# A change to a kernel

A Trainium2 kernel in Tile. Each change is traced through the code before it is run; then its result is given, and at the end why.

## The inputs

From the reference program:

~~~python
kernel_name = 'mk_gnn_resnorm_d2_gnn_r8_920a73'
~~~

The reference program's inputs, by name, type and shape:

~~~text
x: float32 [6250, 160]
src: int32 [200000]
dst: int32 [200000]
edge_attr_10: float32 [200000, 10]
edge_attr_4: float32 [200000, 4]
node_vec1: float32 [6250, 1]
L0_gnn_W1: float32 [64, 64]
L0_gnn_W2: float32 [32, 64]
L0_gnn_W3: float32 [64, 32]
L0_gnn_W4: float32 [32, 32]
L0_gnn_W5: float32 [32, 32]
L0_gnn_Ws: float32 [64, 64]
L0_gnn_Wv: float32 [32, 32]
L1_gnn_W_si0: float32 [64, 64]
L1_gnn_W_si1: float32 [32, 32]
L1_gnn_W_l1_0: float32 [64, 64]
L1_gnn_W_l1_1: float32 [32, 32]
L1_gnn_W_l2_00: float32 [64, 64]
L1_gnn_W_l2_10: float32 [32, 64]
L1_gnn_W_l2_01: float32 [64, 32]
L1_gnn_W_l2_11: float32 [32, 32]
L1_gnn_W_fc1: float32 [10, 100]
L1_gnn_W_fc2: float32 [100, 192]
~~~

## The kernel

This version passes the check below. Parts that the changes do not touch are left out, as marked.

~~~python
import math
from contextlib import ExitStack
import concourse.bass as bass
import concourse.tile as tile
from concourse import bass_isa, mybir
from concourse.bass import ds
from concourse.masks import make_identity
from concourse._compat import with_exitstack
F32 = mybir.dt.float32
BF16 = mybir.dt.bfloat16
I32 = mybir.dt.int32
AF = mybir.ActivationFunctionType
ALU = mybir.AluOpType
AX = mybir.AxisListType
PSUM = bass.MemoryType.PSUM
P = 128
N = 6250
E = 200000
D = 160
M0, M1 = 64, 32
J = 4
CH = P * J
NCH = -(-E // CH)
NB = -(-N // P)
EPS = 1e-5
UNROLL = 4
C0 = 1.0 / math.sqrt(M0 + M1)
C1 = math.sqrt(3.0 / (M0 + 2 * M1))
INV3 = 1.0 / math.sqrt(3.0)
INV6 = 1.0 / math.sqrt(6.0)
LIN_S = 1.0 / math.sqrt(M0)
LIN_V = 1.0 / math.sqrt(M1)
FC_SCALE = math.sqrt(2.0) / math.sqrt(10.0) / math.sqrt(100.0)
L2_SCALE = 0.5 / math.sqrt(M0 + M1) / math.sqrt(16.0)
W = 32
NW = N + W + 2
HALF = 312
NWIN = HALF + 2 * (NCH - HALF)
WIDTHS = ((3, 32), (128, 16), (208, 24), (HALF, 32), (NCH, 24))
GRING = 8
PREPARE = 8
def closing(b):
    f = math.sqrt(min(1.0, P * (b + 1) / N))
    return min(NCH - 1, math.ceil((E * f + 5.0 * math.sqrt(E * f * (1.0 - f))) / CH) - 1)
def windows(c):
    return (c,) if c < HALF else (HALF + 2 * (c - HALF), HALF + 2 * (c - HALF) + 1)
def width(c):
    return next(w for end, w in WIDTHS if c < end)
@with_exitstack
def gnn_kernel(ctx: ExitStack, tc: tile.TileContext, x, src, dst, ea, sh, avec,
# ... lines 51 to 54 left out
    keep = ctx.enter_context(tc.tile_pool(name="keep", bufs=1))
    rel = keep.tile([P, NCH, J], F32, name="rel")
    srcs = keep.tile([P, NCH, J], I32, name="srcs")
    low = keep.tile([1, NWIN + 1], I32, name="low")
    fits = keep.tile([1, 1], I32, name="fits")
    ident = keep.tile([P, P], F32, name="ident")
    iota = keep.tile([P, W], F32, name="iota")
    early = keep.tile([P, 2, J, D], F32, name="early")
    ahead = {}
    with tc.manual_schedule(), tc.tile_pool(name="ends", bufs=1) as ep:
        dsts = ep.tile([P, NCH, J], I32, name="dsts")
        closed = ep.tile([1, NWIN], F32, name="closed")
        wide = ep.tile([1, NWIN], F32, name="wide")
        def fill(row, chunk, end, value):
            if chunk < end:
                nc.vector.memset(row[:, windows(chunk)[0]:windows(end - 1)[-1] + 1], float(value))
        ends = [-1] + [closing(b) for b in range(NB)]
        for b in range(NB):
            fill(closed, ends[b] + 1, ends[b + 1] + 1, P * b)
        for (end, w), begin in zip(WIDTHS, (0,) + tuple(e for e, _ in WIDTHS)):
            fill(wide, begin, end, w)
        nc.scalar.dma_start(srcs, src)
        nc.sync.dma_start(dsts, dst)
# ... lines 78 to 82 left out
        mm = ep.tile([P, 2, NWIN], F32, name="mm")
        halves = [(slice(64 * h, 64 * h + 64), slice(HALF + h, NWIN, 2), slice(HALF, NCH)) for h in range(2)]
        parts = [(slice(0, P), slice(0, HALF), slice(0, HALF))] + halves
        nc.vector.memset(mm[:, :, HALF:NWIN], -2.0 * N)
        for rows, wins, chunks in parts:
            nc.vector.tensor_reduce(mm[rows, 0, wins], rel[rows, chunks, :], AX.X, ALU.max)
            nc.vector.tensor_reduce(mm[rows, 1, wins], rel[rows, chunks, :], AX.X, ALU.min)
            nc.vector.tensor_scalar(mm[rows, 1, wins], mm[rows, 1, wins], -1.0, None, op0=ALU.mult)
        mx = ep.tile([P, 2, NWIN], F32, name="mx")
        nc.gpsimd.partition_all_reduce(mx.rearrange("p a c -> p (a c)"), mm.rearrange("p a c -> p (a c)"),
                                       P, bass_isa.ReduceOp.max)
        ahead[1] = gathered(nc, early[:, 1], srcs, x, 1)
        nc.vector.memset(low, 0)
        lowf = ep.tile([1, NWIN], F32, name="lowf")
        nc.vector.tensor_scalar(lowf, mx[0:1, 1, :], -1.0, 0.0, op0=ALU.mult, op1=ALU.max)
        nc.vector.tensor_scalar(low[:, 0:NWIN], lowf, float(N), None, op0=ALU.min)
        far = ep.tile([1, 4], F32, name="far")
        span = ep.tile([1, NWIN], F32, name="span")
        nc.vector.tensor_add(span, mx[0:1, 0, :], mx[0:1, 1, :])
        nc.vector.tensor_sub(span, span, wide)
        nc.vector.tensor_reduce(far[:, 0:1], span, AX.X, ALU.max)
        nc.vector.tensor_reduce(far[:, 1:3], mx[0:1, :, :], AX.X, ALU.max)
        nc.vector.tensor_add(closed, closed, mx[0:1, 1, :])
        nc.vector.tensor_reduce(far[:, 3:4], closed, AX.X, ALU.max)
        lim = ep.tile([1, 4], F32, name="lim")
        for i, v in enumerate((0, N + 1, 1, 1)):
            nc.vector.memset(lim[:, i:i + 1], float(v))
        nc.vector.tensor_tensor(far, far, lim, op=ALU.is_lt)
        nc.vector.tensor_reduce(fits, far, AX.X, ALU.min)
        for rows, wins, chunks in parts:
            n = chunks.stop - chunks.start
            nc.vector.tensor_tensor(rel[rows, chunks, :], rel[rows, chunks, :],
                                    mx[rows, 1, wins][:, :, None].to_broadcast([rows.stop - rows.start, n, J]),
                                    op=ALU.add)
    go = nc.values_load(fits[0:1, 0:1], min_val=0, max_val=1,
                        skip_runtime_bounds_check_because="a comparison's result")
    with tc.If(go > 0) as both:
        windowed(tc, x, srcs, rel, low, ident, iota, early, ahead, ea, sh, avec, *weights, out)
    with both.Else():
        general(tc, x, srcs, rel, dst, ea, sh, avec, *weights, out)
def gathered(nc, g, srcs, table, c):
    for j in range(J):
        nc.gpsimd.indirect_dma_start(out=g[:, j, :], out_offset=None, in_=table,
                                     in_offset=bass.IndirectOffsetOnAxis(ap=srcs[:, c, j:j + 1], axis=0))
    return g
@with_exitstack
def windowed(ctx: ExitStack, tc: tile.TileContext, x, srcs, rel, low, ident, iota, early, ahead, ea, sh, avec,
# ... lines 130 to 132 left out
    const = ctx.enter_context(tc.tile_pool(name="const", bufs=1))
    dram = ctx.enter_context(tc.tile_pool(name="dram", bufs=1, space=bass.MemoryType.DRAM))
    ytab = dram.tile([N, D], F32, name="ytab")
    btab = dram.tile([N, D], F32, name="btab")
    acc = const.tile([P, 5, NW], F32, name="acc")
    bank = ctx.enter_context(tc.tile_pool(name="bank", bufs=1, space=PSUM)).tile([P, 512], F32, name="bank")
    ring = const.tile([P, 3, J, 4, W], F32, name="S")
    eps = const.tile([P, 1], F32, name="eps")
    nc.vector.memset(eps, EPS)
    zero = const.tile([P, 5], F32, name="zero")
    nc.vector.memset(zero, 0.0)
    a_sb = const.tile([P, NB], F32, name="a_sb")
    wb = const.tile([P, 5, D], F32, name="wb")
    wn = const.tile([P, 2 * D], F32, name="wn")
    wn2 = const.tile([M1, 2 * D], F32, name="wn2")
    wc = const.tile([P, 5, D], F32, name="wc")
    fc1 = const.tile([P, 100], F32, name="fc1")
    fc2 = const.tile([100, 192], F32, name="fc2")
    def clear(k):
        nc.scalar.activation(acc[:, k, :], zero[:, 0:1].to_broadcast([P, NW]), AF.Copy)
    def prepare(wp, wpp):
# ... lines 154 to 159 left out
        wss = wp.tile([M0, M0], F32, name="wss")
        nc.sync.dma_start(wss, ws)
        wvs = wp.tile([M1, M1], F32, name="wvs")
        nc.sync.dma_start(wvs, wv)
        def product(name, wt, right, scale):
            k, m = wt.shape
            n = right.shape[1]
            ts = wp.tile([k, m], F32, name=name + "_t")
            nc.sync.dma_start(ts, wt)
            pp = wpp.tile([P, D], F32, name="ph")[:m, :n]
            nc.tensor.matmul(pp, ts, right, start=True, stop=True)
            r = wp.tile([m, n], F32, name=name + "_s")
            nc.scalar.activation(r, pp, AF.Copy, scale=scale)
            return r
        p1 = product("p1", w1t, wss, C0 * LIN_S)
        p2 = product("p2", w2t, wss, C0 * INV3 * LIN_S)
        p3 = product("p3", w3t, wvs, C1 * INV3 * LIN_V)
        p4 = product("p4", w4t, wvs, C1 * INV3 * LIN_V)
        p5 = product("p5", w5t, wvs, C1 * INV6 * LIN_V)
        def put(k, block, half, w, vec, sign=1.0):
            g, r = block, k
            cols = slice(0, M0) if vec is None else slice(M0 + M1 * vec, M0 + M1 * (vec + 1))
            nc.vector.tensor_scalar(wb[32 * r:32 * r + 32, g, cols], w[32 * half:32 * half + 32, :],
                                    sign, None, op0=ALU.mult)
        for half in range(2):
            put(0, half, half, p1, None)
            for i in range(3):
                put(i + 1, half, half, p3, i)
        for i in range(3):
# ... lines 189 to 191 left out
            put((i + 1) % 3 + 1, 2 + (i + 2) % 3, 0, p5, i, -1.0)
        for o, (w_0, w_1) in enumerate(((wl10, wl11), (wsi0, wsi1))):
            nc.sync.dma_start(wn[0:M0, o * D:o * D + M0], w_0)
            for i in range(2):
# ... lines 196 to 213 left out
    def sums(layer, table, gp, hp):
        with ExitStack() as s:
            wp = s.enter_context(tc.tile_pool(name=f"w{layer}", bufs=2))
            np_ = s.enter_context(tc.tile_pool(name=f"n{layer}", bufs=2))
            if not layer:
                pn = s.enter_context(tc.tile_pool(name="pn", bufs=1, space=PSUM))
                up = s.enter_context(tc.tile_pool(name="up", bufs=1))
            pa = s.enter_context(tc.tile_pool(name=f"pa{layer}", bufs=3 if layer else 4, space=PSUM))
            if layer:
                xp = s.enter_context(tc.tile_pool(name="xp", bufs=1))
                ph_ = s.enter_context(tc.tile_pool(name="ph", bufs=1, space=PSUM))
                pp = s.enter_context(tc.tile_pool(name="pp", bufs=2, space=PSUM))
            s.enter_context(tc.manual_schedule())
            G, S, SH, ET, H, M, PA, AT, RAW = {}, {}, {}, {}, {}, {}, {}, {}, {}
            def load(c):
                if layer or c not in ahead:
                    G[c] = gathered(nc, gp.tile([P, J, D], F32, name="g"), srcs, table, c)
                else:
                    G[c] = ahead.pop(c)
                if c % 4 == 0 and layer:
                    if c % 8:
                        et = xp.tile([P, 2, CH], F32, name="et")
                    else:
                        et = early.rearrange("p a j d -> p (a j d)")
                        et = et[:, :2 * CH].rearrange("p (s e) -> p s e", s=2)
                    ET[c // 4] = et
                    for i in range(2):
                        if c + 4 <= NCH:
                            nc.sync.dma_start(et[64 * i:64 * i + 10, :, :],
                                              ea[:, c * CH:(c + 4) * CH].rearrange("f (s i e) -> f s i e", s=2, i=2)[:, :, i, :])
                        else:
                            for k in range(c + i, NCH, 2):
                                nc.sync.dma_start(et[64 * i:64 * i + 10, (k - c) // 2, :], ea[:, k * CH:(k + 1) * CH])
                if c == 0:
                    attributes(0)
                if c % 32 == 12:
                    attributes(c // 32 + 1)
            def attributes(b):
                n = min(32, NCH - 32 * b)
                if n <= 0:
                    return
                raw = RAW[b] = hp.tile([P, 512], F32, name="raw", bufs=1)
                if n < 32:
                    nc.vector.memset(raw, 0.0)
                for q in range(4):
                    nc.sync.dma_start(raw[32 * q:32 * q + n, :],
                                      sh[32 * b:32 * b + n, 32 * q:32 * q + 32, :].rearrange("c p f -> c (p f)"))
            def turn(b):
                if b in RAW:
                    SH[b] = hp.tile([P, 16, 32], F32, name="sh")
                    nc.vector.transpose(SH[b], RAW.pop(b).rearrange("r (p f) -> r f p", f=16))
            def onehot(c):
                if c == 0:
                    turn(0)
                if c % 32 == 20:
                    turn(c // 32 + 1)
                w = width(c)
                oh = bank[:, :J * W].rearrange("p (j n) -> p j n", n=W)
                nc.vector.tensor_tensor(oh[:, :, :w], iota[:, None, :w].to_broadcast([P, J, w]),
                                        rel[:, c, :, None].to_broadcast([P, J, w]), op=ALU.is_equal)
                S[c] = ring[:, c % 3]
                attr = SH[c // 32][:, :, c % 32].rearrange("p (j k) -> p j k", j=J)
                nc.vector.tensor_tensor(S[c][:, :, :, :w], oh[:, :, None, :w].to_broadcast([P, J, 4, w]),
                                        attr[:, :, :, None].to_broadcast([P, J, 4, w]), op=ALU.mult)
            def hidden(c):
                if c % 2 == 0:
                    ph = H["p"] = ph_.tile([100, 2, CH], F32, name="ph")
                    for i in range(min(2, NCH - c)):
                        g = 64 * i
                        nc.tensor.matmul(ph[:, i, :], fc1[g:g + 10, :], ET[c // 4][g:g + 10, c % 4 // 2, :],
                                         start=True, stop=True)
                H[c] = wp.tile([100, J, P], F32, name="h")
                nc.scalar.activation(H[c], H["p"][:, c % 2, :].rearrange("f (p j) -> f j p", j=J),
                                     AF.Relu, scale=FC_SCALE)
            def message(c):
                m = M[c] = wp.tile([P, J, 320], F32, name="m")
                h = H.pop(c)
                for q in range(0, J, 2):
                    pw = pp.tile([P, 2, 192], F32, name="pw")
# ... lines 293 to 304 left out
            def matmuls(c):
                one = S.pop(c)
                t = M.pop(c) if layer else G[c]
                n = t.shape[2]
                h = P // len(windows(c))
                PA[c] = [pa.tile([P, n + D], F32, name="ab") for w in windows(c)]
                for j in range(J):
                    for i, ab in enumerate(PA[c]):
                        nc.tensor.matmul(ab[:, :n], one[h * i:h * i + h, j, :, :], t[h * i:h * i + h, j, :],
                                         start=(j == 0), stop=(j == J - 1), skip_group_check=True)
                del G[c]
            def add(c):
                for w, ab in zip(windows(c), PA.pop(c)):
                    if w % 8 == 0:
                        n = min(8, NWIN - w)
                        _, AT[w // 8] = nc.values_load_multi_w_load_instructions(
                            low[0:1, w:w + n], engines=[mybir.EngineType.DVE], min_val=0, max_val=N,
                            skip_runtime_bounds_check_because="clamped on chip")
                    n = D * (layer + 1)
                    tr = ab[:, n:].rearrange("p (b f) -> p b f", f=W)
                    blocks = ab[:, :n].rearrange("p (l b f) -> p l b f", b=5, f=32)
                    if layer:
                        nc.vector.transpose(tr, blocks[:, 1])
                        nc.vector.transpose(tr[0:32], blocks[0:32, 0])
                    else:
                        nc.vector.transpose(tr, blocks[:, 0])
                    v = acc[:, :, ds(AT[w // 8][w % 8], width(c))]
                    nc.vector.tensor_tensor(v, v, tr[:, :, :width(c)], op=ALU.add)
            T = {}
            def rows(b):
                return min(P, N - b * P)
            def projected(name, pool, weights, b):
                r = rows(b)
                po = T[name, b] = pool.tile([P, D], F32, name=name)
                for g in range(5):
                    lhs = acc[:, g, b * P:b * P + r]
                    nc.tensor.matmul(po[:r], lhs, weights[:, g, :], start=(g == 0), stop=(g == 4))
            def deviation(b):
                r = rows(b)
                sd = T["sd", b] = np_.tile([P, 1], F32, name="sd")
                nc.scalar.activation(sd[:r], T["mv", b][:r, 1:2], AF.Sqrt, bias=eps[:r])
            def moments(b, z):
                r = rows(b)
                stats = np_.tile([P, 6], F32, name="stats")
                nc.vector.bn_stats(stats[:r], z[:r])
                mv = T["mv", b] = np_.tile([P, 2], F32, name="mv")
                nc.vector.bn_aggr(mv[:r], stats[:r])
            def normed(name, b):
                r = rows(b)
                rs = np_.tile([P, 1], F32, name="rs")
                nc.vector.reciprocal(rs[:r], T.pop(("sd", b))[:r])
                o = T[name, b] = T.pop(("z", b))
                nc.vector.tensor_scalar(o[:r], o[:r], T.pop(("mv", b))[:r, 0:1], rs[:r],
                                        op0=ALU.subtract, op1=ALU.mult)
            def rows_of(name, table, b):
                k = 2 if layer else 4
                if b % k == 0:
                    n = min(k, N // P - b)
                    some = T[name + "s", b // k] = np_.tile([P, k, D], F32, name=name)
                    if n > 0:
                        nc.sync.dma_start(some[:, :n, :], table[b * P:(b + n) * P, :].rearrange("(t p) d -> p t d", p=P))
                    else:
                        nc.sync.dma_start(some[:rows(b), 0, :], table[b * P:b * P + rows(b), :])
                T[name, b] = T[name + "s", b // k][:, b % k, :]
            def fetch(b):
                rows_of("xt", x, b)
            def project(b):
                projected("ph", pn, wb, b)
            def rectify(b):
                r = rows(b)
                rl = T["rl", b] = np_.tile([P, D], F32, name="rl")
                nc.scalar.activation(rl[:r], T.pop(("ph", b))[:r], AF.Relu)
                nc.scalar.activation(acc[:, :, b * P:b * P + r], zero[:, :, None].to_broadcast([P, 5, r]), AF.Copy)
            def residual(b):
                r = rows(b)
                z = T["z", b] = np_.tile([P, D], F32, name="z")
                nc.vector.scalar_tensor_tensor(z[:r], T.pop(("xt", b))[:r], 2.0, T.pop(("rl", b))[:r],
                                               op0=ALU.mult, op1=ALU.add)
                moments(b, z)
            def turned(b):
                r = rows(b)
                x1 = T["x1", b]
                xp = T["xp", b] = pn.tile([P, 2, P], F32, name="xp")
                nc.tensor.transpose(xp[:, 0, :r], x1[:r, 0:P], ident[:r, :r])
                nc.tensor.transpose(xp[:M1, 1, :r], x1[:r, P:D], ident[:r, :r])
            def kept(b):
                r = rows(b)
                xp = T.pop(("xp", b))
                xT = T["xT", b] = np_.tile([P, 2, P], F32, name="xT")
                nc.scalar.activation(xT[:, 0, :r], xp[:, 0, :r], AF.Copy)
                nc.scalar.activation(xT[:M1, 1, :r], xp[:M1, 1, :r], AF.Copy)
            def linear(b):
                r = rows(b)
                xT = T.pop(("xT", b))
                pl = T["pl", b] = pn.tile([P, 2 * D], F32, name="pl")
                nc.tensor.matmul(pl[:r], xT[:, 0, :r], wn, start=True, stop=False)
                nc.tensor.matmul(pl[:r], xT[:M1, 1, :r], wn2, start=False, stop=True)
            def written(b):
                r = rows(b)
                pl = T.pop(("pl", b))
                y = np_.tile([P, D], F32, name="y")
                nc.scalar.activation(y[:r], pl[:r, 0:D], AF.Copy, scale=a_sb[:r, b:b + 1])
                nc.scalar.dma_start(ytab[b * P:b * P + r, :], y[:r])
                base = np_.tile([P, D], F32, name="base")
                nc.vector.scalar_tensor_tensor(base[:r], pl[:r, D:2 * D], a_sb[:r, b:b + 1], T.pop(("x1", b))[:r],
                                               op0=ALU.mult, op1=ALU.add)
                nc.sync.dma_start(btab[b * P:b * P + r, :], base[:r])
            def fetch_base(b):
                rows_of("base", btab, b)
            def project_last(b):
                r = rows(b)
                po = T["po", b] = bank[:, J * W:J * W + D]
                for g in range(5):
                    lhs = acc[:, g, b * P:b * P + r]
                    nc.tensor.matmul(po[:r], lhs, wc[:, g, :], start=(g == 0), stop=(g == 4))
            def residual_last(b):
                r = rows(b)
                z = T["z", b] = np_.tile([P, D], F32, name="z")
                nc.vector.scalar_tensor_tensor(z[:r], T.pop(("po", b))[:r], a_sb[:r, b:b + 1],
                                               T.pop(("base", b))[:r], op0=ALU.mult, op1=ALU.add)
                moments(b, z)
            def sent(b):
                normed("o", b)
                nc.sync.dma_start(out[b * P:b * P + rows(b), :], T.pop(("o", b))[:rows(b)])
            if layer:
                stages = [(load, 0), (onehot, 1), (hidden, 1), (add, 4), (message, 2), (matmuls, 3)]
                parts = [(fetch_base, 3), (project_last, 5), (residual_last, 6), (deviation, 7), (sent, 8)]
            else:
                stages = [(load, 0), (onehot, 1), (add, lambda c: 5 if c < HALF else 3), (matmuls, 2)]
                parts = [(fetch, 4), (project, 6), (rectify, 7), (residual, 8), (deviation, 9),
                         (lambda b: normed("x1", b), 10), (turned, 11), (kept, 12), (linear, 13), (written, 14)]
            for t in range(NCH + 15):
                for f, lag in stages:
                    for c in range(max(0, t - 5), min(NCH, t + 1)):
                        if t - c == (lag(c) if callable(lag) else lag):
                            f(c)
                for f, lag in parts:
                    for b in range(NB):
                        if closing(b) == t - lag:
                            f(b)
                if not layer and t < 5:
                    clear(t)
                if not layer and t == PREPARE:
                    prepare(up, pn)
    with tc.tile_pool(name="g", bufs=GRING) as gp, tc.tile_pool(name="sh", bufs=2) as hp:
        sums(0, x, gp, hp)
        sums(1, ytab, gp, hp)
@with_exitstack
def general(ctx: ExitStack, tc: tile.TileContext, x, srcs, rel, dst, ea, sh, avec,
# ... lines 454 to 456 left out
    const = ctx.enter_context(tc.tile_pool(name="any_const", bufs=1))
    dram = ctx.enter_context(tc.tile_pool(name="any_dram", bufs=1, space=bass.MemoryType.DRAM))
    ytab = dram.tile([N, D], F32, name="ytab")
    dsts = rel.bitcast(I32)
    nc.sync.dma_start(dsts, dst)
    a_sb = const.tile([P, NB], F32, name="a_sb")
    nc.sync.dma_start(a_sb, avec)
    ident = const.tile([P, P], F32, name="ident")
    make_identity(nc, ident)
    iota = const.tile([P, P], F32, name="iota")
    nc.gpsimd.iota(iota, pattern=[[1, P]], base=0, channel_multiplier=0,
                   allow_small_or_imprecise_dtypes=True)
    blk = const.tile([P, NB], F32, name="blk")
    nc.gpsimd.iota(blk, pattern=[[P, NB]], base=0, channel_multiplier=0,
                   allow_small_or_imprecise_dtypes=True)
    zl = const.tile([P, P], BF16, name="zl")
    nc.vector.memset(zl, 0.0)
    zr = const.tile([P, 512], BF16, name="zr")
    nc.vector.memset(zr, 0.0)
    eps = const.tile([P, 1], F32, name="eps")
    nc.vector.memset(eps, EPS)
    bnd = const.tile([1, 2, NB], I32, name="bnd")
    with tc.tile_pool(name="any_rng", bufs=1) as rp, tc.tile_pool(name="any_rngp", bufs=1, space=PSUM) as rpp:
        dstf = rp.tile([P, NCH, J], F32, name="dstf")
        nc.vector.tensor_copy(dstf, dsts)
        mm = rp.tile([P, 2, NCH], F32, name="mm")
        nc.vector.tensor_reduce(mm[:, 0, :], dstf, AX.X, ALU.max)
        nc.vector.tensor_reduce(mm[:, 1, :], dstf, AX.X, ALU.min)
        nc.vector.tensor_scalar(mm[:, 1, :], mm[:, 1, :], -1.0, None, op0=ALU.mult)
        mx = rp.tile([P, 2, NCH], F32, name="mx")
        nc.gpsimd.partition_all_reduce(mx.rearrange("p a c -> p (a c)"), mm.rearrange("p a c -> p (a c)"),
                                       P, bass_isa.ReduceOp.max)
        ends = rp.tile([P, 2], F32, name="ends")
        nc.gpsimd.iota(ends[:, 0:1], pattern=[[0, 1]], base=0, channel_multiplier=P,
                       allow_small_or_imprecise_dtypes=True)
        nc.vector.tensor_scalar(ends[:, 1:2], ends[:, 0:1], -1.0, float(-P), op0=ALU.mult, op1=ALU.add)
        cs = rp.tile([P, 2, NCH], F32, name="cs")
        nc.gpsimd.iota(cs[:, 0, :], pattern=[[1, NCH]], base=1, channel_multiplier=0,
                       allow_small_or_imprecise_dtypes=True)
        nc.vector.tensor_scalar(cs[:, 1, :], cs[:, 0, :], -1.0, float(NCH + 1), op0=ALU.mult, op1=ALU.add)
        t = rp.tile([P, NCH], F32, name="t")
        nc.vector.tensor_scalar(t, mx[:, 1, :], ends[:, 1:2], None, op0=ALU.is_gt)
        touch = rp.tile([P, NCH], F32, name="touch")
        nc.vector.scalar_tensor_tensor(touch, mx[:, 0, :], ends[:, 0:1], t, op0=ALU.is_ge, op1=ALU.mult)
        nc.vector.tensor_mul(cs, cs, touch[:, None, :].to_broadcast([P, 2, NCH]))
        far = rp.tile([P, 2], F32, name="far")
        nc.vector.tensor_reduce(far, cs, AX.X, ALU.max)
        st = rp.tile([P, 2], F32, name="st")
        nc.vector.tensor_scalar(st[:, 0:1], far[:, 1:2], -1.0, float(NCH), op0=ALU.mult, op1=ALU.add)
        nc.vector.tensor_sub(st[:, 1:2], far[:, 0:1], st[:, 0:1])
        nc.vector.tensor_scalar(st[:, 1:2], st[:, 1:2], 0.0, None, op0=ALU.max)
        nc.vector.tensor_scalar(st[:, 0:1], st[:, 0:1], float(NCH - 1), None, op0=ALU.min)
        for i in range(2):
            pt = rpp.tile([1, P], F32, name="pt")
            nc.tensor.transpose(pt, st[:, i:i + 1], ident)
            nc.vector.tensor_copy(bnd[:, i, :], pt[:, :NB])
    wb = const.tile([P, 5, D], F32, name="wb")
    nc.vector.memset(wb, 0.0)
    wn = const.tile([P, 2 * D], F32, name="wn")
    nc.vector.memset(wn, 0.0)
    wn2 = const.tile([M1, 2 * D], F32, name="wn2")
    nc.vector.memset(wn2, 0.0)
    wc = const.tile([P, 4, D], F32, name="wc")
    nc.vector.memset(wc, 0.0)
    fc1 = const.tile([10, 100], F32, name="fc1")
    nc.scalar.dma_start(fc1, wfc1)
    fc2 = const.tile([100, 192], F32, name="fc2")
    nc.scalar.dma_start(fc2, wfc2)
    with tc.tile_pool(name="any_wp", bufs=1) as wp, tc.tile_pool(name="any_wpp", bufs=2, space=PSUM) as wpp:
        wss = wp.tile([M0, M0], F32, name="wss")
        nc.sync.dma_start(wss, ws)
        wvs = wp.tile([M1, M1], F32, name="wvs")
        nc.sync.dma_start(wvs, wv)
        def product(name, wt, right, scale):
            k, m = wt.shape
            n = right.shape[1]
            ts = wp.tile([k, m], F32, name=name + "_t")
            nc.sync.dma_start(ts, wt)
            pp = wpp.tile([m, n], F32, name="pp")
            nc.tensor.matmul(pp, ts, right, start=True, stop=True)
            r = wp.tile([m, n], F32, name=name + "_s")
            nc.scalar.activation(r, pp, AF.Copy, scale=scale)
            return r
        p1 = product("p1", w1t, wss, C0 * LIN_S)
        p2 = product("p2", w2t, wss, C0 * INV3 * LIN_S)
        p3 = product("p3", w3t, wvs, C1 * INV3 * LIN_V)
        p4 = product("p4", w4t, wvs, C1 * INV3 * LIN_V)
        p5 = product("p5", w5t, wvs, C1 * INV6 * LIN_V)
        def put(k, block, half, w, vec, sign=1.0):
            g, r = divmod(5 * k + block, 4)
            cols = slice(0, M0) if vec is None else slice(M0 + M1 * vec, M0 + M1 * (vec + 1))
            nc.vector.tensor_scalar(wb[32 * r:32 * r + 32, g, cols], w[32 * half:32 * half + 32, :],
                                    sign, None, op0=ALU.mult)
        for half in range(2):
            put(0, half, half, p1, None)
            for i in range(3):
                put(i + 1, half, half, p3, i)
        for i in range(3):
# ... lines 555 to 557 left out
            put((i + 1) % 3 + 1, 2 + (i + 2) % 3, 0, p5, i, -1.0)
        for o, (w_0, w_1) in enumerate(((wl10, wl11), (wsi0, wsi1))):
            nc.sync.dma_start(wn[0:M0, o * D:o * D + M0], w_0)
            for i in range(2):
# ... lines 562 to 567 left out
        def place(block, half, w, vec):
            g, r = divmod(block, 4)
            cols = slice(0, M0) if vec is None else slice(M0 + M1 * vec, M0 + M1 * (vec + 1))
            nc.scalar.dma_start(wc[32 * r:32 * r + 32, g, cols], w[32 * half:32 * half + 32, :])
        for half in range(2):
            place(half, half, w00, None)
            for i, blocks in enumerate(((6, 7), (8, 10), (11, 12))):
                place(blocks[half], half, w01, i)
        for i, block in enumerate((5, 9, 13)):
            place(2 + i, 0, w11, i)
            place(block, 0, w10, None)
        for g in range(4):
            rows = P if g < 3 else M0
            nc.vector.tensor_scalar(wc[:rows, g, :], wc[:rows, g, :], L2_SCALE, None, op0=ALU.mult)
        for block in (5, 9, 13):
# ... lines 583 to 585 left out
    base = const.tile([P, NB, D], F32, name="base")
    def sums(layer, table, acc):
        width = acc.shape[2]
        banks = -(-width // 512)
        with ExitStack() as s:
            pipe_pool = s.enter_context(tc.tile_pool(name=f"any_pipe{layer}", bufs=1))
            work = s.enter_context(tc.tile_pool(name=f"any_work{layer}", bufs=3))
            ps_acc = s.enter_context(tc.tile_pool(name=f"any_psa{layer}", bufs=1, space=PSUM))
            ps_w = s.enter_context(tc.tile_pool(name=f"any_psw{layer}", bufs=2, space=PSUM)) if layer else None
            with tc.For_i(0, NB, 1) as b:
# ... lines 596 to 599 left out
                ids = work.tile([P, P], F32, name="ids", bufs=1)
                first = work.tile([P, 1], F32, name="first", bufs=1)
                nc.vector.tensor_copy(first, blk[:, ds(b, 1)])
                nc.vector.tensor_scalar(ids, iota, first, None, op0=ALU.add)
                ps = ps_acc.tile([P, banks, 512], F32, name="ps")
                for k in range(banks):
                    nc.tensor.matmul(ps[:, k, :], zl, zr, start=True, stop=False, skip_group_check=True)
                def chunk(i):
                    return nc.s_assert_within(lo + i, 0, NCH - 1,
                                              skip_runtime_bounds_check_because="lo + n is at most NCH")
                def load(pipe, i):
                    c = chunk(i)
                    idx = pipe.intermediate_tile([P, J], I32, name="idx")
                    nc.gpsimd.tensor_copy(idx, srcs[:, ds(c, 1), :].rearrange("p a j -> p (a j)"))
                    g = [pipe.intermediate_tile([P, D], F32, name=f"g{j}") for j in range(J)]
                    for j in range(J):
                        nc.gpsimd.indirect_dma_start(
                            out=g[j], out_offset=None, in_=table,
                            in_offset=bass.IndirectOffsetOnAxis(ap=idx[:, j:j + 1], axis=0))
                    s4 = pipe.intermediate_tile([P, J, 4], F32, name="s4")
                    nc.sync.dma_start(s4.rearrange("p j k -> p (j k)"),
                                      sh[ds(c, 1), :, :].rearrange("c p f -> p (c f)"))
                    r = (idx, s4, *g)
                    if layer:
                        et = pipe.intermediate_tile([10, CH], F32, name="et")
                        nc.sync.dma_start(et, ea[:, ds(c * CH, CH)])
                        r = (et,) + r
                    return r
                def compute(pipe, i, r):
                    c = chunk(i)
                    if layer:
                        et, *r = r
                    idx, s4, *g = r
                    df = work.tile([P, J], F32, name="df")
                    nc.vector.tensor_copy(df, dsts[:, ds(c, 1), :].rearrange("p a j -> p (a j)"))
                    if layer:
                        ph = ps_w.tile([100, CH], F32, name="ph")
                        nc.tensor.matmul(ph, fc1, et, start=True, stop=True)
                        h = work.tile([100, CH], F32, name="h", bufs=2)
                        nc.scalar.activation(h, ph, AF.Relu, scale=FC_SCALE)
                        hv = h.rearrange("f (p j) -> f j p", j=J)
                    for j in range(J):
                        oh = work.tile([P, P], F32, name="oh")
                        nc.vector.tensor_scalar(oh, ids, df[:, j:j + 1], None, op0=ALU.is_equal)
                        os = work.tile([P, 4, P], F32, name="os")
# ... lines 645 to 648 left out
                        if layer:
                            pw = ps_w.tile([P, 192], F32, name="pw")
                            nc.tensor.matmul(pw, hv[:, j, :], fc2, start=True, stop=True)
                            m = messages(pw, g[j], work)
                            parts = [m[:, 0:160],
                                     m[:, 160:384].rearrange("p (a f) -> p a f", f=32)[:, 0:5:2, :],
                                     m[:, 224:320],
                                     m[:, 160:384].rearrange("p (a f) -> p a f", f=32)[:, 2:7:2, :]]
                            outs = [ps[:, 0, 0:160]] + [ps[:, 0, 160 + 96 * k:256 + 96 * k] for k in range(3)]
                        else:
                            parts = [g[j]] * 4
                            outs = [ps[:, k // 2, (k % 2) * D:(k % 2) * D + D] for k in range(4)]
                        for k in range(4):
                            nc.tensor.matmul(outs[k], os[:, k, :], parts[k], start=False, stop=False,
                                             skip_group_check=True)
                tc.For_i_pipelined([load, compute], 0, n, pool=pipe_pool, unroll=UNROLL)
# ... lines 665 to 671 left out
    def messages(pw, y, work):
        m = work.tile([P, 384], F32, name="m")
        blocks = m[:, 160:384].rearrange("p (a f) -> p a f", f=32)
        y1 = y[:, M0:].rearrange("p (d u) -> p d u", d=3)
        nc.vector.tensor_mul(m[:, 0:64], pw[:, 0:64], y[:, 0:64])
        nc.vector.tensor_mul(m[:, 64:160].rearrange("p (d u) -> p d u", d=3), y1,
                             pw[:, None, 128:160].to_broadcast([P, 3, 32]))
        nc.vector.tensor_mul(blocks[:, 2:5:2, :], pw[:, 64:128].rearrange("p (a f) -> p a f", a=2),
                             y[:, 0:64].rearrange("p (a f) -> p a f", a=2))
        nc.vector.tensor_mul(blocks[:, 0:7:3, :], y1, pw[:, None, 160:192].to_broadcast([P, 3, 32]))
        return m
    def norm(o, z, rows, pool):
        stats = pool.tile([P, 6], F32, name="stats")
        nc.vector.bn_stats(stats[:rows], z)
        mv = pool.tile([P, 2], F32, name="mv")
        nc.vector.bn_aggr(mv[:rows], stats[:rows])
        sd = pool.tile([P, 1], F32, name="sd")
        nc.scalar.activation(sd[:rows], mv[:rows, 1:2], AF.Sqrt, bias=eps[:rows])
        rs = pool.tile([P, 1], F32, name="rs")
        nc.vector.reciprocal(rs[:rows], sd[:rows])
        nc.vector.tensor_scalar(o, z, mv[:rows, 0:1], rs[:rows], op0=ALU.subtract, op1=ALU.mult)
    with tc.tile_pool(name="any_acc0p", bufs=1) as ap0:
        acc = ap0.tile([P, NB, 4 * D], F32, name="acc0")
        sums(0, x, acc)
        with tc.tile_pool(name="any_n0", bufs=3) as np_, tc.tile_pool(name="any_n0t", bufs=1, space=PSUM) as pt, \
                tc.tile_pool(name="any_n0m", bufs=2, space=PSUM) as pm:
            for b in range(NB):
                r = min(P, N - b * P)
                xt = np_.tile([P, D], F32, name="xt")
                nc.sync.dma_start(xt[:r], x[b * P:b * P + r, :])
                tp = pt.tile([P, 5, P], F32, name="tp")
                for g in range(5):
                    nc.tensor.transpose(tp[:, g, :], acc[:, b, g * P:(g + 1) * P], ident)
                at = np_.tile([P, 5, P], F32, name="at")
                nc.vector.tensor_copy(at[:, 0:2, :], tp[:, 0:2, :])
                nc.scalar.activation(at[:, 2:5, :], tp[:, 2:5, :], AF.Copy)
                ph = pm.tile([P, D], F32, name="ph")
                for g in range(5):
                    nc.tensor.matmul(ph, at[:, g, :], wb[:, g, :], start=(g == 0), stop=(g == 4))
                rl = np_.tile([P, D], F32, name="rl")
                nc.scalar.activation(rl, ph, AF.Relu)
                z = np_.tile([P, D], F32, name="z")
                nc.vector.scalar_tensor_tensor(z[:r], xt[:r], 2.0, rl[:r], op0=ALU.mult, op1=ALU.add)
                x1 = np_.tile([P, D], F32, name="x1")
                norm(x1[:r], z[:r], r, np_)
                xp = pt.tile([P, 2, P], F32, name="xp")
                nc.tensor.transpose(xp[:, 0, :r], x1[:r, 0:P], ident[:r, :r])
                nc.tensor.transpose(xp[:M1, 1, :r], x1[:r, P:D], ident[:r, :r])
                xT = np_.tile([P, 2, P], F32, name="xT")
                nc.scalar.activation(xT[:, 0, :r], xp[:, 0, :r], AF.Copy)
                nc.vector.tensor_copy(xT[:M1, 1, :r], xp[:M1, 1, :r])
                pl = pm.tile([P, 2 * D], F32, name="pl")
                nc.tensor.matmul(pl[:r], xT[:, 0, :r], wn, start=True, stop=False)
                nc.tensor.matmul(pl[:r], xT[:M1, 1, :r], wn2, start=False, stop=True)
                y = np_.tile([P, D], F32, name="y")
# ... lines 727 to 730 left out
    with tc.tile_pool(name="any_acc1p", bufs=1) as ap1:
        acc = ap1.tile([P, NB, 448], F32, name="acc1")
        sums(1, ytab, acc)
        with tc.tile_pool(name="any_n1", bufs=3) as np_, tc.tile_pool(name="any_n1t", bufs=2, space=PSUM) as pt, \
                tc.tile_pool(name="any_n1m", bufs=2, space=PSUM) as pm:
            for b in range(NB):
                r = min(P, N - b * P)
                tp = pt.tile([P, 4, P], F32, name="tp")
                at = np_.tile([P, 4, P], F32, name="at")
# ... lines 740 to 745 left out
                po = pm.tile([P, D], F32, name="po")
# ... lines 747 to 749 left out
                z = np_.tile([P, D], F32, name="z")
                nc.vector.scalar_tensor_tensor(z[:r], po[:r], a_sb[:r, b:b + 1], base[:r, b, :],
                                               op0=ALU.mult, op1=ALU.add)
                o = np_.tile([P, D], F32, name="o")
                norm(o[:r], z[:r], r, np_)
                nc.sync.dma_start(out[b * P:b * P + r, :], o[:r])
def kernel(**inputs):
# ... lines 757 to 760 left out
    ep = NCH * CH
    def by_component(v):
        return np.concatenate([v[:, :M0], v[:, M0:].reshape(N, M1, 3).transpose(0, 2, 1).reshape(N, 3 * M1)], 1)
    def padded(v, rows, value=0):
        return np.concatenate([v, np.full((rows - v.shape[0],) + v.shape[1:], value, v.dtype)], 0)
    def ends(v, value):
        return padded(v, ep, value).reshape(NCH, P, J).transpose(1, 0, 2)
    arrays = {
# ... lines 769 to 777 left out
    for name, key in (("ws", "L0_gnn_Ws"), ("wv", "L0_gnn_Wv"), ("wsi0", "L1_gnn_W_si0"), ("wsi1", "L1_gnn_W_si1"),
                      ("wl10", "L1_gnn_W_l1_0"), ("wl11", "L1_gnn_W_l1_1"), ("w00", "L1_gnn_W_l2_00"),
                      ("w10", "L1_gnn_W_l2_10"), ("w01", "L1_gnn_W_l2_01"), ("w11", "L1_gnn_W_l2_11"),
                      ("wfc1", "L1_gnn_W_fc1"), ("wfc2", "L1_gnn_W_fc2")):
# ... lines 782 to 784 left out
    args = [nc.dram_tensor(f"in_{k}", v.shape, mybir.dt.from_np(v.dtype), kind="ExternalInput").ap()
            for k, v in arrays.items()]
    args.append(nc.dram_tensor("out_0", (N, D), F32, kind="ExternalOutput").ap())
# ... lines 788 to 793 left out
~~~

## The check

Each version is built for the chip and then run in the instruction-level simulator with its race detector on. The run must end, and the outputs must be finite and agree with the reference within bounds. A version can fail by a data race, a semaphore race, a deadlock, NaN or inf, wrong values, a read of memory that it has not written, or a refusal by the build. The simulator fills memory that was never written with NaN and refuses most reads of bytes that still belong to an earlier tile. Tile gives a tile its slot at its first write; tiles of one tag take their slots in the order in which the code first writes them, while other ready work may be reordered; a deadlock over slots is found when the kernel is built.

## Change 1, to the kernel above

~~~diff
--- before.py
+++ after.py
@@ -39,9 +39,37 @@
 WIDTHS = ((3, 32), (128, 16), (208, 24), (HALF, 32), (NCH, 24))
 GRING = 8
 PREPARE = 8
+def expected(node, sign):
+    f = math.sqrt(min(1.0, node / N))
+    return (E * f + sign * 5.0 * math.sqrt(E * f * (1.0 - f))) / CH
+def opening(b):
+    return max(0, math.floor(expected(P * b, -1.0)))
 def closing(b):
-    f = math.sqrt(min(1.0, P * (b + 1) / N))
-    return min(NCH - 1, math.ceil((E * f + 5.0 * math.sqrt(E * f * (1.0 - f))) / CH) - 1)
+    return min(NCH - 1, math.ceil(expected(P * (b + 1), 1.0)) - 1)
+def interleaved():
+    units, groups = HALF // 8, list(range(HALF, NCH, 4))
+    order = []
+    for u in range(units):
+        order += range(8 * u, 8 * u + 8)
+        while len(groups) > 3 and (17 - (len(groups) - 3) + 1) * units <= (u + 1) * 18:
+            order += range(groups[0], min(groups.pop(0) + 4, NCH))
+    for g in groups:
+        order += range(g, min(g + 4, NCH))
+    return order
+ORDER = interleaved()
+POS = {c: i for i, c in enumerate(ORDER)}
+LATE = next(b for b in range(NB) if opening(b) >= HALF)
+def closings():
+    last = -3
+    at = {}
+    for i, b in sorted((max(POS[c] for c in range(opening(b), closing(b) + 1)), b) for b in range(NB)):
+        last = at[b] = max(i, last + 3)
+    return at
+CLOSE = closings()
+def floor_of(c):
+    done = [b for b in range(NB) if CLOSE[b] < POS[c]]
+    near = [b for b in done if (b >= LATE) == (c >= HALF)] or [b for b in done if b < LATE]
+    return P * (max(near) + 1) if near else 0
 def windows(c):
     return (c,) if c < HALF else (HALF + 2 * (c - HALF), HALF + 2 * (c - HALF) + 1)
 def width(c):
@@ -68,9 +96,11 @@
         def fill(row, chunk, end, value):
             if chunk < end:
                 nc.vector.memset(row[:, windows(chunk)[0]:windows(end - 1)[-1] + 1], float(value))
-        ends = [-1] + [closing(b) for b in range(NB)]
-        for b in range(NB):
-            fill(closed, ends[b] + 1, ends[b + 1] + 1, P * b)
+        begin = 0
+        for c in range(1, NCH + 1):
+            if c == NCH or floor_of(c) != floor_of(begin):
+                fill(closed, begin, c, floor_of(begin))
+                begin = c
         for (end, w), begin in zip(WIDTHS, (0,) + tuple(e for e, _ in WIDTHS)):
             fill(wide, begin, end, w)
         nc.scalar.dma_start(srcs, src)
@@ -96,16 +126,17 @@
         lowf = ep.tile([1, NWIN], F32, name="lowf")
         nc.vector.tensor_scalar(lowf, mx[0:1, 1, :], -1.0, 0.0, op0=ALU.mult, op1=ALU.max)
         nc.vector.tensor_scalar(low[:, 0:NWIN], lowf, float(N), None, op0=ALU.min)
-        far = ep.tile([1, 4], F32, name="far")
+        far = ep.tile([1, 5], F32, name="far")
         span = ep.tile([1, NWIN], F32, name="span")
         nc.vector.tensor_add(span, mx[0:1, 0, :], mx[0:1, 1, :])
         nc.vector.tensor_sub(span, span, wide)
         nc.vector.tensor_reduce(far[:, 0:1], span, AX.X, ALU.max)
-        nc.vector.tensor_reduce(far[:, 1:3], mx[0:1, :, :], AX.X, ALU.max)
+        for i, row in enumerate((mx[0:1, 0, 0:HALF], mx[0:1, 0, HALF:NWIN], mx[0:1, 1, :])):
+            nc.vector.tensor_reduce(far[:, i + 1:i + 2], row, AX.X, ALU.max)
         nc.vector.tensor_add(closed, closed, mx[0:1, 1, :])
-        nc.vector.tensor_reduce(far[:, 3:4], closed, AX.X, ALU.max)
-        lim = ep.tile([1, 4], F32, name="lim")
-        for i, v in enumerate((0, N + 1, 1, 1)):
+        nc.vector.tensor_reduce(far[:, 4:5], closed, AX.X, ALU.max)
+        lim = ep.tile([1, 5], F32, name="lim")
+        for i, v in enumerate((0, P * LATE, N + 1, 1, 1)):
             nc.vector.memset(lim[:, i:i + 1], float(v))
         nc.vector.tensor_tensor(far, far, lim, op=ALU.is_lt)
         nc.vector.tensor_reduce(fits, far, AX.X, ALU.min)
@@ -231,7 +262,7 @@
                 else:
                     G[c] = ahead.pop(c)
                 if c % 4 == 0 and layer:
-                    if c % 8:
+                    if POS[c] % 8 >= 4:
                         et = xp.tile([P, 2, CH], F32, name="et")
                     else:
                         et = early.rearrange("p a j d -> p (a j d)")
@@ -244,35 +275,36 @@
                         else:
                             for k in range(c + i, NCH, 2):
                                 nc.sync.dma_start(et[64 * i:64 * i + 10, (k - c) // 2, :], ea[:, k * CH:(k + 1) * CH])
-                if c == 0:
-                    attributes(0)
-                if c % 32 == 12:
-                    attributes(c // 32 + 1)
-            def attributes(b):
-                n = min(32, NCH - 32 * b)
-                if n <= 0:
-                    return
-                raw = RAW[b] = hp.tile([P, 512], F32, name="raw", bufs=1)
+                for first, n in GROUPS:
+                    if fetched[first] == POS[c]:
+                        attributes(first, n)
+            GROUPS = sorted(((a, min(32, end - a)) for begin, end in ((0, HALF), (HALF, NCH))
+                             for a in range(begin, end, 32)), key=lambda g: POS[g[0]])
+            fetched, last = {}, -2
+            for first, n in GROUPS:
+                fetched[first] = max(0, POS[first] - 8, last + 2)
+                last = POS[first]
+            def group(c):
+                return c - (c - (c >= HALF) * HALF) % 32
+            def attributes(first, n):
+                raw = RAW[first] = hp.tile([P, 512], F32, name="raw")
                 if n < 32:
                     nc.vector.memset(raw, 0.0)
                 for q in range(4):
                     nc.sync.dma_start(raw[32 * q:32 * q + n, :],
-                                      sh[32 * b:32 * b + n, 32 * q:32 * q + 32, :].rearrange("c p f -> c (p f)"))
-            def turn(b):
-                if b in RAW:
-                    SH[b] = hp.tile([P, 16, 32], F32, name="sh")
-                    nc.vector.transpose(SH[b], RAW.pop(b).rearrange("r (p f) -> r f p", f=16))
+                                      sh[first:first + n, 32 * q:32 * q + 32, :].rearrange("c p f -> c (p f)"))
+            def turn(first):
+                sht = SH[first] = hp.tile([P, 16, 32], F32, name="sh1" if first >= HALF else "sh0")
+                nc.vector.transpose(sht, RAW.pop(first).rearrange("r (p f) -> r f p", f=16))
             def onehot(c):
-                if c == 0:
-                    turn(0)
-                if c % 32 == 20:
-                    turn(c // 32 + 1)
+                if group(c) == c:
+                    turn(c)
                 w = width(c)
                 oh = bank[:, :J * W].rearrange("p (j n) -> p j n", n=W)
                 nc.vector.tensor_tensor(oh[:, :, :w], iota[:, None, :w].to_broadcast([P, J, w]),
                                         rel[:, c, :, None].to_broadcast([P, J, w]), op=ALU.is_equal)
-                S[c] = ring[:, c % 3]
-                attr = SH[c // 32][:, :, c % 32].rearrange("p (j k) -> p j k", j=J)
+                S[c] = ring[:, POS[c] % 3]
+                attr = SH[group(c)][:, :, c - group(c)].rearrange("p (j k) -> p j k", j=J)
                 nc.vector.tensor_tensor(S[c][:, :, :, :w], oh[:, :, None, :w].to_broadcast([P, J, 4, w]),
                                         attr[:, :, :, None].to_broadcast([P, J, 4, w]), op=ALU.mult)
             def hidden(c):
@@ -357,15 +389,8 @@
                 nc.vector.tensor_scalar(o[:r], o[:r], T.pop(("mv", b))[:r, 0:1], rs[:r],
                                         op0=ALU.subtract, op1=ALU.mult)
             def rows_of(name, table, b):
-                k = 2 if layer else 4
-                if b % k == 0:
-                    n = min(k, N // P - b)
-                    some = T[name + "s", b // k] = np_.tile([P, k, D], F32, name=name)
-                    if n > 0:
-                        nc.sync.dma_start(some[:, :n, :], table[b * P:(b + n) * P, :].rearrange("(t p) d -> p t d", p=P))
-                    else:
-                        nc.sync.dma_start(some[:rows(b), 0, :], table[b * P:b * P + rows(b), :])
-                T[name, b] = T[name + "s", b // k][:, b % k, :]
+                t = T[name, b] = np_.tile([P, D], F32, name=name)
+                nc.sync.dma_start(t[:rows(b)], table[b * P:b * P + rows(b), :])
             def fetch(b):
                 rows_of("xt", x, b)
             def project(b):
@@ -430,23 +455,22 @@
                 stages = [(load, 0), (onehot, 1), (hidden, 1), (add, 4), (message, 2), (matmuls, 3)]
                 parts = [(fetch_base, 3), (project_last, 5), (residual_last, 6), (deviation, 7), (sent, 8)]
             else:
-                stages = [(load, 0), (onehot, 1), (add, lambda c: 5 if c < HALF else 3), (matmuls, 2)]
+                stages = [(load, 0), (onehot, 1), (add, 3), (matmuls, 2)]
                 parts = [(fetch, 4), (project, 6), (rectify, 7), (residual, 8), (deviation, 9),
                          (lambda b: normed("x1", b), 10), (turned, 11), (kept, 12), (linear, 13), (written, 14)]
-            for t in range(NCH + 15):
+            for t in range(max(CLOSE.values()) + 16):
                 for f, lag in stages:
-                    for c in range(max(0, t - 5), min(NCH, t + 1)):
-                        if t - c == (lag(c) if callable(lag) else lag):
-                            f(c)
+                    if 0 <= t - lag < NCH:
+                        f(ORDER[t - lag])
                 for f, lag in parts:
                     for b in range(NB):
-                        if closing(b) == t - lag:
+                        if CLOSE[b] == t - lag:
                             f(b)
                 if not layer and t < 5:
                     clear(t)
                 if not layer and t == PREPARE:
                     prepare(up, pn)
-    with tc.tile_pool(name="g", bufs=GRING) as gp, tc.tile_pool(name="sh", bufs=2) as hp:
+    with tc.tile_pool(name="g", bufs=GRING) as gp, tc.tile_pool(name="sh", bufs=1) as hp:
         sums(0, x, gp, hp)
         sums(1, ytab, gp, hp)
 @with_exitstack
~~~

### Trace

1. Diff by hunk.
 - Helpers: `ORDER`/`POS` (processing order), `LATE`, `CLOSE` (per-block closing time), `floor_of`.
 - `closed` is filled from `floor_of`.
 - `far`/`lim` go from 4 to 5 columns, with a separate bound for windows 0..HALF.
 - `et` alternates by `POS[c] % 8`.
 - `attributes`/`turn` are keyed by group start; tags `raw`, `sh0`, `sh1`, in a pool whose `bufs` goes from 2 to 1.
 - `ring` slot becomes `POS[c] % 3`.
 - `rows_of` uses one [P, D] tile per block.
 - Layer 0 `add` lag becomes 3.
 - The main loop runs over `ORDER` and `CLOSE`.

2. `ORDER`. NCH = 391, so `units` = 39 and `groups` = 312, 316, ..., 388 (20). The k-th group goes in after unit ceil(39k/18): after 3, 5, 7, 9, 11, 13, 16, ..., 37 for k = 17. Three groups remain for the end. Thus POS[312] = 24, POS[32] = 36, POS[311] = 379, and chunks 380..390 sit at 380..390. Every chunk occurs once, and each run starts at a multiple of 4.

3. Window registers. `if w % 8 == 0` loads eight lows. An early unit is 8 windows. A late group is 4 chunks, hence 8 windows starting at 312, 320, ...; the last starts at 464 with n = 6. Runs are never split, so `AT[w // 8]` is always loaded by the first chunk of its own run. Closed.

4. `et`. Group starts have POS 0, 4, 8, ...; buffers alternate between `early` and `xp`. A group at p is read by `hidden` at p+1 and p+3 (pairs), and its buffer is reloaded at p+8. Group 388 takes the else branch: 388 and 390 for i = 0, 389 for i = 1. `hidden(390)` reads only i = 0. Nothing unwritten is read.

5. Attribute groups. Group starts in POS order: 0, 24 (312), 36, 76, 116, 156, 192 (344), 196 (160), 236, 272, 312, 352 (288), 360 (376). `fetched`: 0, 16, 28, ..., 184, max(188, 194) = 194, ..., 344, max(352, 354) = 354. Each is at most its POS, and `turn` comes at POS+1. The preceding `turn` is at last+1, before the next `raw` at last+2, so one `raw` slot suffices. `sh0` is rewritten only after the last `onehot` of the preceding early group, and `sh1` likewise for late groups; both sit in program order on VectorE. Short groups (24 and 15 rows) have `memset(raw, 0.0)` first. Closed.

6. `ring`. Chunks 0, 1, 2 hold POS 0, 1, 2 at width 32, so all three slots are written in full before narrower widths leave old columns. `add` uses only `tr[:, :, :width(c)]`. Finite leftovers never reach `acc`.

7. PSUM `ab`. At each t, `add(t-3)` precedes `matmuls(t-2)` in layer 0, and `add(t-4)` precedes `matmuls(t-3)` in layer 1. At most two tiles are alive when the next chunk asks, and the older chunk's are consumed first; 4 and 3 slots suffice.

8. Do closed blocks receive later sums? `LATE`: opening(b) >= 312 needs a node near 4032, so b = 32, and `far[:, 1]` demands early chunks below 4096. Within each half, POS rises with c, so a chunk after CLOSE[b] is beyond closing(b). `closed` plus minus-the-minimum below 1 checks min >= floor on chip; otherwise `general` runs. Window columns reaching a late block from an early chunk add zeros, since no one-hot matches. `add` ends at CLOSE+3 (layer 0) and CLOSE+4 (layer 1), before projection at +6 and +5. Values hold.

9. `far`: three reductions of [1, 312], [1, 158] and [1, 470] into columns 1..3, span in 0, closed in 4; `lim` fills all five. The operands are SBUF rows at partition 0, legal on VectorE.

10. Lifetimes in the block pipeline, with `np_` at `bufs=2`. `xt` lives from +4 to +8 and, at spacing 3, the third fetch is at +10; closed. `base` in layer 1 lives from +3 to +6; the second fetch is at +6 and finds the other slot. `rl`, `mv`, `xT` live one or two steps. PSUM `ph`, `xp`, `pl` live one step each.

11. Tag `z` in layer 0: `residual` writes it at +8, `normed` renames it by `o = T[name, b] = T.pop(("z", b))`, and `written` at +14 reads it through `T.pop(("x1", b))[:r]`. That is a life of 6 steps with two slots. Does a third `z` come within 6 steps? `closings` permits 3 and 3: `last = at[b] = max(i, last + 3)`.

12. Actual tail numbers:
 - Block 29: closing 307, POS 375.
 - Block 30: opening 304, closing 313, so its maximum POS is that of 311, 379.
 - Block 31: 309..317, also 379.
 - Blocks 46, 47, 48: closings 383, 387, 390, at the same POS.
 CLOSE becomes 375 (if not pushed), 379, 382, 385, 388, 391 for 29, 30, 31, 46, 47, 48.

13. Run t = 393. Block 46: 385 + 8 = 393, `residual(46)`. Block 30: 379 + 14 = 393, `written(30)`. The loop is `for f, lag in parts`, and `residual` stands before `written`. So the code first-writes `z(46)` while `z(30)` and `z(31)` hold both slots; `z(30)` is released only after the `base` operation of `written(30)`, issued later on VectorE. Both are `nc.vector.scalar_tensor_tensor`, and the Trainium skill gives VectorE a strict FIFO queue. A wait placed before `z(46)` blocks the very operation that would end it. The same recurs at 31/47 (t = 396) and 46/48 (t = 399).

14. Would the old code have met this? Its tail closings are 371, 375, 379, 383, 387, 390: sums of two gaps of 8, 8, 8, 7, so the third `z` came at least one step after `written`. The new spacing of 3 removes that step.

15. Can the scheduler move `written(30)` ahead? `s.enter_context(tc.manual_schedule())` encloses these stages, and the stage order (`add` before `matmuls`) suggests code order is meant to stand. If ready work may still be reordered there, `base(30)` has its `pl(30)` from t = 392 and could go first. That is the one opening left.

16. Weighing. Indices, attribute groups, windows and values hold. The only fault found is the `z` slot cycle at t = 393, certain if code order stands under `manual_schedule`, and discovered at the build. The forecast is a deadlock over the two `z` slots, with the scheduler's freedom as the remaining doubt.

Verdict before the run: it deadlocks (chance of passing: 27 in 100).

### Result

The version deadlocked.

~~~text
DeadlockException: Deadlock detected!
Tile z_12264 (needed by I-12265, InstTensorScalarPtr from kernel.py::406) is waiting for a slot of tag 'z' (without tag= or offset=, a tile's tag is its name) of pool 'n0' (bufs=2); all of that tag's slots are held by z_12065, z_12186.
If the tiles on a line above must be live at the same time, raise bufs= for their tag or give some of them another tag.
  line 812, in kernel: with tile.TileContext(nc) as tc:
~~~

## Trying a fix

Steps 11 to 13 found this cycle, but name wrong early blocks. Recounted, LATE is 40: `CLOSE` is 379, 382, 385 for blocks 38, 39, 47. So z_12065 and z_12186 are blocks 38 and 39; z_12264 is block 47, requested at t = 393 before `written(38)`.

~~~diff
--- before.py
+++ after.py
@@ -403,5 +403,5 @@
             def residual(b):
                 r = rows(b)
-                z = T["z", b] = np_.tile([P, D], F32, name="z")
+                z = T["z", b] = np_.tile([P, D], F32, name="z", bufs=3)
                 nc.vector.scalar_tensor_tensor(z[:r], T.pop(("xt", b))[:r], 2.0, T.pop(("rl", b))[:r],
                                                op0=ALU.mult, op1=ALU.add)
~~~

A `z` lives from +8 to +14 and closings are at least 3 apart, so a fourth comes no earlier than +17 and three slots suffice. The extra 640 bytes per partition fit in what `xt` gave up, 3840 bytes. Layer 1 frees `z` at +8, before its third at +12. The other layer 0 lives in the block pipeline are shorter than 6. The remaining doubt is a race or a wrong value that the build failure kept from view. Chance of passing: 87 in 100.

The patched version read memory that it had not written, or went out of bounds.

~~~text
RuntimeError: Attempt to read data for sbuf tensor acc_213 (id: 22) accessed memory that's partially uninitialized
~~~

### A second try, on top of the first

The `z` cycle is gone, since the build now ends; a fault that it hid shows. The message names `acc`. Layer 0 calls `clear(t)` for t = 0 to 4, after the stages of each t. Under the change's `(add, 3)`, `add(0)` runs at t = 3 and reads `acc[:, :, ds(...)]`, all five planes, while only planes 0 to 2 are filled; `clear(3)` follows it and `clear(4)` comes at t = 4. The old lag of 5 put `add(0)` behind all five. The repair must fill five planes by t = 2 and leave the new lag alone. Two planes a step do so: 0 and 1, 2 and 3, then 4. The other early touches hold: `ring` gets its full width at POS 0 to 2, and `prepare` at t = 8 precedes `project(0)` at 14.

~~~diff
--- before.py
+++ after.py
@@ -467,6 +467,7 @@
                         if CLOSE[b] == t - lag:
                             f(b)
-                if not layer and t < 5:
-                    clear(t)
+                if not layer and t < 3:
+                    for k in range(2 * t, min(5, 2 * t + 2)):
+                        clear(k)
                 if not layer and t == PREPARE:
                     prepare(up, pn)
~~~

All five planes are written in code order by the end of t = 2, one step before the first `add`, and each exactly once, so no sum is erased. No tile is added, and ScalarE only takes the same five activations earlier. Later reads of `acc` follow `rectify` or this fill. What remains is the numeric comparison over the new order, where a floor or a cleared block could still be wrong; the recount found none. Chance of passing: 88 in 100.

The patched version passed the check.

The last run confirms that both faults are gone for the check, though no chip ran the patched version. The patch cures them and keeps the new order and lags. It gives up 640 bytes per partition for a third `z`; spacing closings by `last + 4` instead would also part `residual` from `written`, untested. The third slot is tested with the earlier clears.

Some numbers in the two tries are false, because they miss the square root in `f = math.sqrt(min(1.0, node / N))`. `LATE` is 32, as step 8 says, and `CLOSE` is 379, 382, 385, 388 and 391 for blocks 30, 31, 46, 47 and 48, as step 12 says. So z_12065 and z_12186 are blocks 30 and 31, and z_12264 is block 46; this mapping is inferred from the code. In the second try, `project(0)` comes at t = 75, not 14, and the first projection is `project(32)` at t = 72. `prepare` at t = 8 precedes both.

## Why change 1 failed

Under `manual_schedule`, with the new tile's first write and the old one's last read on one engine, a tile needs another slot, a wider spacing, a shorter life or the other stage order where its life equals `bufs` times the spacing and the loop writes the new tile before the old one's last read. Under `manual_schedule` the written order stood, as the first run bears out: `for f, lag in parts` reaches `residual` before `written`.

The wider old spacing kept these lines safe. The old closings of the last six blocks are 371, 375, 379, 383, 387 and 390, so a third `z` came at least 7 + 8 = 15 steps after a closing, against a last read at 14.

The second fault follows another rule: every plane must be written before its first read. The early `add` lag of 5 had placed that read behind all five clears.

On a chip. The build stops while the instructions are being ordered, so no program exists and nothing reaches a chip.

The trace in hindsight. The forecast was right in kind. Steps 11 and 13 decided it: the life of `z` from +8 to +14, and `residual` written before `written` at t = 393.

Step 8, "Values hold.", is false, since it overlooks the first `add`. At t = 3 planes 3 and 4 of `acc` have not been cleared, which the run after the first try showed; step 16, "windows and values hold", repeats it. The patched version clears all five by t = 2.

The first result settles the doubt of step 15: the scheduler did not move the older block's `base` operation ahead.

To carry over. When a change shortens the spacing or lag of a software-pipelined loop under `manual_schedule`, compare each tile's lifetime with `bufs` times the spacing. Where the lifetime is longer and the new tile's first write and the old one's last read are on one engine, the tag needs more slots, a wider spacing or a shorter lifetime; where they are equal, check which stage the loop writes first in that trip. Also check that the first trip of any stage moved earlier still follows the initialisation it relies on.
